# A change to a kernel

A Trainium2 kernel in raw Bass. Each change is traced through the code before it is run; then its result is given, and at the end why.

## The inputs

From the reference program:

~~~python
kernel_name = 'mk_gnn_ffn_d4_gnn_r16_bab3b4'
~~~

The reference program's inputs, by name, type and shape:

~~~text
x: float32 [625, 512]
src: int32 [20000]
dst: int32 [20000]
edge_attr_4: float32 [20000, 4]
edge_attr_8: float32 [20000, 8]
L0_gnn_W1: float32 [512, 512]
L0_gnn_b1: float32 [512]
L0_gnn_W2: float32 [512, 512]
L0_gnn_b2: float32 [512]
L0_ffn_Ws: float32 [512, 8]
L0_ffn_bs: float32 [8]
L0_ffn_W1: float32 [8, 512, 128]
L0_ffn_b1: float32 [8, 128]
L0_ffn_W2: float32 [8, 128, 512]
L0_ffn_b2: float32 [8, 512]
L1_gnn_W_up0: float32 [128, 128]
L1_gnn_W_up1: float32 [128, 128]
L1_gnn_W_mlp1: float32 [8, 64]
L1_gnn_W_mlp2: float32 [64, 64]
L1_gnn_W_mlp3: float32 [64, 64]
L1_gnn_W_mlp4: float32 [64, 512]
L1_gnn_W_out0: float32 [256, 128]
L1_gnn_W_out1: float32 [256, 128]
L1_ffn_W1: float32 [128, 512]
L1_ffn_b1: float32 [128]
L1_ffn_W2: float32 [128, 128]
L1_ffn_b2: float32 [128]
L1_ffn_W3: float32 [512, 128]
L1_ffn_b3: float32 [512]
L2_gnn_W: float32 [512, 1024]
L2_gnn_b: float32 [512]
L2_ffn_W_ih: float32 [4, 2048, 512]
L2_ffn_W_hh: float32 [4, 2048, 512]
L2_ffn_b_ih: float32 [4, 2048]
L2_ffn_b_hh: float32 [4, 2048]
L2_ffn_W_sel: float32 [4, 1536]
L2_ffn_b_sel: float32 [4]
L3_gnn_W_l: float32 [512, 512]
L3_gnn_b_l: float32 [512]
L3_gnn_W_r: float32 [512, 512]
L3_gnn_gamma: float32 [512]
L3_gnn_beta: float32 [512]
L3_ffn_w_q: float32 [512, 512]
L3_ffn_keys: float32 [8, 256, 2, 32]
L3_ffn_weight_down_embed: float32 [4096, 512]
L3_ffn_weight_up_embed: float32 [4096, 512]
~~~

## The kernel

This version passes the check below. Parts that the changes do not touch are left out, as marked.

~~~python
from contextlib import ExitStack
import numpy as np
import concourse.bass as bass
from concourse import mybir
F32 = mybir.dt.float32
F16 = mybir.dt.float16
BF16 = mybir.dt.bfloat16
I32 = mybir.dt.int32
U32 = mybir.dt.uint32
ALU = mybir.AluOpType
ACT = mybir.ActivationFunctionType
X_AXIS = mybir.AxisListType.X
ds = bass.ds
N = 625
D = 512
NT, TN = 5, 125
KC = D // 128
E = 20000
TE = 125
ET = E // TE
UNIT = 2 * TE
# ... lines 22 to 28 stand in the diff
HALVES = ((0, 313), (313, 312))
BANK = 512
EXPERTS, EXPERT_F = 8, 128
MUL, HIDDEN, RADIAL = 128, 64, 8
SILU_2MOM = 1.679177
CELLS, GATES = 4, 4 * D
CELL_COLS = 2 * KC * GATES
PAIRS = CELLS * CELLS
# ... lines 37 to 80 left out
def stage_graph(nc, src_in, dst_in, dst_rows_in, iota, ident, ones, src_i, dst_f, adj, count, dis, rcount, bounds, more):
    RING = UT
    SETS = 3
    with ExitStack() as ctx:
# ... lines 85 to 102 left out
        best = sb("vote_best", [2 * GROUPS, 1], F32)
# ... lines 104 to 119 left out
        with nc.psum_tensor("ps_adj", [128, 8 * BANK], F32) as ps:
            with nc.Block() as block:
# ... lines 122 to 134 left out
                def _(v):
# ... lines 136 to 142 left out
                    v.sem_inc(ready, 1)
# ... lines 144 to 157 left out
                    v.sem_inc(ready, 1)
                    v.wait_ge(zeroed, 1)
                    link(nc.vector.tensor_reduce(best[:], ps[0:2 * GROUPS, VOTES * BANK:VOTES * BANK + UNITS], X_AXIS, ALU.max))
                    v.sem_inc(ready, 1)
# ... lines 162 to 168 left out
                    v.sem_inc(ready, 1)
                    for j in range(NT):
                        first, units = bound(v, j, 0, UNITS - 1), bound(v, GROUPS + j, 1, UNITS)
                        with v.Fori(0, units) as i:
                            unit = nc.s_assert_within(first + i, 0, UNITS - 1, skip_runtime_bounds_check_because="first + count is at most the number of units")
                            for r in range(RING):
                                v.wait_ge(used[j], i * RING + (r + 1))
                                nc.vector.tensor_scalar(hot_s[r][:], iota_h[0:TE, :], src_f[:, ds(unit * RING + r, 1)], None, ALU.is_equal).then_inc(hots[j], 1)
                                nc.vector.tensor_scalar(hot_d[r][:], iota_h[0:TE, j * TN:(j + 1) * TN], dst_f[:, ds(unit * RING + r, 1)], None, ALU.is_equal).then_inc(hots[j], 1)
# ... lines 178 to 182 left out
                    v.sem_inc(ready, 1)
# ... lines 184 to 189 left out
                def _(a):
                    a.wait_ge(ready, 4)
                    for j in range(NT):
# ... lines 193 to 195 left out
                        nc.scalar.copy(adj[:, 0:4, j * TN:(j + 1) * TN], ps[0:TN, at:at + 4 * TN].rearrange("p (s n) -> p s n", s=4)).then_inc(moved, 1)
                        nc.scalar.copy(adj[:, 4, j * TN:(j + 1) * TN], ps[0:TN, at + BANK:at + BANK + TN]).then_inc(moved, 1)
# ... lines 198 to 200 left out
                def _(pe):
                    pe.wait_ge(ready, 2)
                    nc.tensor.transpose(ps[0:2 * GROUPS, VOTES * BANK:VOTES * BANK + UNITS], votes[:], ident[0:UNITS, 0:UNITS]).then_inc(zeroed, 1)
# ... lines 204 to 231 left out
def stage_layernorm(nc, tag, ident, x, xn, xt=None, chunk=None, tiles=NT):
    chunk = chunk or (lambda c: slice(c * 128, (c + 1) * 128))
    with ExitStack() as ctx:
# ... lines 235 to 240 left out
        ps = [ctx.enter_context(nc.psum_tensor(f"{tag}_ps{b}", [128, BANK], F32)) for b in range(2)]
# ... lines 242 to 281 left out
def stage_aggregate(nc, tag, src, adj, out_t):
    with ExitStack() as ctx:
        ps = [ctx.enter_context(nc.psum_tensor(f"{tag}_ps{b}", [128, BANK], F32)) for b in range(4)]
# ... lines 285 to 309 left out
def stage_gcn_project(nc, tag, z_t, w, bias, dis, out, x):
    with ExitStack() as ctx:
        tmp = [ctx.enter_context(nc.sbuf_tensor(f"{tag}_tmp{b}", [TN, D], F32)) for b in range(2)]
        ps = [ctx.enter_context(nc.psum_tensor(f"{tag}_ps{b}", [128, BANK], F32)) for b in range(2)]
# ... lines 314 to 361 left out
def layer_experts(nc, x, ident, ones, ws, bs, w1, b1, w2, b2):
    with ExitStack() as ctx:
        def sb(name, shape, dt=F32):
            return ctx.enter_context(nc.sbuf_tensor(name, shape, dt))
        xn, xt = sb("moe_xn", [TN, NT, D]), sb("moe_xt", [128, KC, N])
# ... lines 367 to 377 left out
        S = {k: new_semaphore(nc, "moe_" + k) for k in ("step", "no_made", "lg_ready", "neg_ready", "exp_ready", "h_raw", "h_ready", "y_ready", "y_used", "g_turned", "g_moved")}
# ... lines 379 to 456 left out
def stage_edge_mlp(nc, feats_in, w1_in, w2_in, w3_in, h3_dram):
    CH = 500
    ROUNDS = E // CH // 4
    with ExitStack() as ctx:
# ... lines 461 to 466 left out
        ps = [[ctx.enter_context(nc.psum_tensor(f"mlp_ps{b}{l}", [128, BANK], F32)) for l in range(3)] for b in range(2)]
# ... lines 468 to 522 left out
def stage_up(nc, xt, up, up0_in, up1_in, up_dram):
    with ExitStack() as ctx:
        w0 = ctx.enter_context(nc.sbuf_tensor("up_w0", [MUL, MUL], F32))
        w1 = ctx.enter_context(nc.sbuf_tensor("up_w1", [MUL, MUL], F32))
        ps = [ctx.enter_context(nc.psum_tensor(f"up_ps{b}", [128, BANK], F32)) for b in range(NT)]
# ... lines 528 to 546 left out
def stage_jobs(nc, iota, bounds, table, first_table, first_count):
    ROW0 = NT
    with ExitStack() as ctx:
# ... lines 550 to 555 left out
        with nc.Block() as block:
            @block.vector
            def _(v):
                link = linker(v, step)
                first = lambda j: b[:, j:j + 1]
# ... lines 561 to 632 left out
def add_messages(nc, v, S, msg, acc, i, offset):
    v.wait_ge(S["acc"], i + 1)
    for b in range(2):
        part = msg[:, ds(offset + b * BANK, BANK)]
        last = nc.vector.tensor_tensor(part, acc[b][0:TN, :], part, ALU.add)
# ... lines 638 to 647 left out
    S = {k: new_semaphore(nc, f"{tag}_{k}") for k in ("tpw", "hot", "dot", "ws0", "out", "vec", "acc", "added", "idx", "seen", "cleared", "h3_in", "ready", "summed")}
    return S, [new_semaphore(nc, f"{tag}_snd_in{a}") for a in range(UT)]
def stage_first_messages(nc, up_dram, h3_dram, B, first_table, first_count, msg):
    S, snd_in = message_semaphores(nc, "fm")
# ... lines 652 to 694 left out
def stage_message_out(nc, tag, msg, wo0_in, wo1_in, ident, x, out, tiles):
    with ExitStack() as ctx:
# ... lines 697 to 704 left out
        with nc.Block() as block:
# ... lines 706 to 723 left out
            def _(a):
                for i, t in enumerate(tiles):
                    if i >= 2:
                        a.wait_ge(ready, i - 1)
                    for b in range(2):
                        k = 2 * i + b
                        a.wait_ge(turned, k + 1)
                        nc.scalar.copy(mt[i % 2][:, 4 * b:4 * b + 4, :], ps_t[k % 4][:, 0:4 * TN].rearrange("p (c n) -> p c n", c=4)).then_inc(moved, 1)
# ... lines 732 to 738 left out
def layer_tensor_product(nc, x, x_first, ident, src_in, dst_in, bounds, whh, msg, attrs_in, feats_in, up0_in, up1_in, w1_in, w2_in, w3_in, w4_in,
                         wo0_in, wo1_in, up_dram, h3_dram):
    at = [0]
    def spare(parts, cols, dt=F32):
# ... lines 743 to 746 left out
    for k, cols, dt in (("idx", 1, I32), ("snd", D, F32), ("hot", TN, F32), ("ws0", MUL, F32), ("dot", MUL, F32), ("m", 1024, F32)):
# ... lines 748 to 750 left out
    with ExitStack() as ctx:
# ... lines 752 to 754 left out
        xt = spare(128, 4 * N).rearrange("p (c n) -> p c n", c=4)
# ... lines 756 to 781 left out
def layer_ode(nc, x, x_first, ident, ones, B, src_msg, w1t_in, b1_in, w2t_in, b2_in, b2_row_in, w3_in, w3t_in, b3_in, b3_row_in, whh_in, whh):
# ... lines 783 to 785 left out
    UN = 4
    CHUNK = GATES // 2
    with ExitStack() as ctx:
# ... lines 789 to 793 left out
        xn, xt = sb("ode_xn", [TN, 1, D]), spare(top, KC * TN).rearrange("p (c n) -> p c n", c=KC)
# ... lines 795 to 808 left out
        part, psum_b = sb("ode_part", [128, 1]), sb("ode_p", [128, 1])
# ... lines 810 to 815 left out
        BUSY, BUSY_A, BUSY_B = 2, 384, 320
# ... lines 817 to 822 left out
        S = {k: new_semaphore(nc, "ode_" + k) for k in ("step", "made", "b3_wide", "ps", "ps_z0", "setup", "a", "b", "wa", "wu", "wz", "zb", "p", "s", "out", "outused")}
# ... lines 824 to 875 left out
        def quarters(ps, w, col, start, stop):
            for j in range(4):
                m = nc.tensor.matmul(ps[32 * j:32 * j + 32, 0:1], w[:, 32 * j:32 * j + 32], col, start=start, stop=stop, skip_group_check=True)
            return m
        def busy(cols, rounds=BUSY):
            for _ in range(rounds):
                for j in range(4):
                    nc.tensor.matmul(ps_busy[32 * j:32 * j + 32, 0:cols], busy_w[:, 32 * j:32 * j + 32], busy_x[:, 0:cols], start=True, stop=True, skip_group_check=True)
# ... lines 884 to 886 left out
        def sum_piece(a, b, third):
            lo_col, hi_col = THIRDS[third]
            for lo, hi in NODE_QUARTERS:
                m = nc.tensor.matmul(acc[b][lo:hi, lo_col:hi_col], B["hot"][a][:, lo:hi], B["m"][a][:, b * BANK + lo_col:b * BANK + hi_col],
                                     start=(a == 0 and third == 0), stop=(a == UT - 1), skip_group_check=True)
            if (b, third) == (1, 2):
                m.then_inc(M["acc" if a else "summed"], 1)
        def weight_piece(a, third):
            lo_col, hi_col = THIRDS[third]
            for lo, hi in EDGE_QUARTERS:
                m = nc.tensor.matmul(ps_w[a][lo:hi, lo_col:hi_col], B["h3"][:, a * TE + lo:a * TE + hi], B["w4"][:, lo_col:hi_col],
                                     start=True, stop=True, skip_group_check=True)
# ... lines 899 to 908 stand in the diff
                weight_piece(0, n - 18)
            else:
                busy(cols + MORE)
        def job_gap(pe, i, r, s):
            if (r, s) == (0, 1):
                pe.wait_ge(M["vec"], i * UT + 2)
                pe.sem_inc(M["ready"], 1)
                busy(EVENT_GAP, 1)
            elif (r, s) == (2, 1):
                pe.wait_ge(M["vec"], i * UT + (UT + 1))
                pe.sem_inc(M["ready"], 1)
                busy(EVENT_GAP, 1)
            elif (r, s) == (2, 2):
                pe.wait_ge(M["h3_in"], i * 16 + 32)
                pe.sem_inc(M["ready"], 1)
                busy(EVENT_GAP, 1)
            elif (r, s) == (3, 2):
                pe.wait_ge(M["added"], i + 2)
                pe.sem_inc(M["ready"], 1)
                busy(EVENT_GAP, 1)
            else:
                busy(BANK, 1)
        def steps_tensor(pe, i, fill, gap):
            for r in range(UN):
                k = i * (4 * UN) + 4 * r
                b = b_col[r]
                for s in range(4):
                    fill(6 * r + (0, 2, 3, 4)[s], BUSY_A)
                    pe.wait_ge(S["a"], k + (s + 1))
                    quarters(ps_a, w2t, a_col[:], False, True).then_inc(S["wa"], 1)
                    if s == 0:
                        pe.wait_ge(S["zb"], i * (2 * UN) + (2 * r + 1))
                        quarters(ps_u, ident, zh[:], True, False)
                        fill(6 * r + 1, BUSY_B)
                    elif s == 1:
                        quarters(ps_u, ident, zh[:], True, False)
                        pe.wait_ge(S["zb"], i * (2 * UN) + (2 * r + 2))
                        quarters(ps_z, m0_parts, ones16[:], False, False)
                        quarters(ps_z, mt_sixth, b[:, 0:1], False, False)
                        gap(r, s)
                    elif s == 2:
                        quarters(ps_u, ident, zf[:], True, False)
                        quarters(ps_z, mt_third, b[:, 1:2], False, False)
                        gap(r, s)
                    else:
                        quarters(ps_z, mt_third, b[:, 2:3], False, False)
                        fill(6 * r + 5, BUSY_B)
                    pe.wait_ge(S["b"], k + (s + 1))
                    if s < 3:
                        quarters(ps_u, mt_full if s == 2 else mt_half, b[:, s:s + 1], False, True).then_inc(S["wu"], 1)
                    else:
                        quarters(ps_z, mt_sixth, b[:, 3:4], False, True).then_inc(S["wz"], 1)
                    quarters(ps_a, b2_parts, ones16[:], True, False)
# ... lines 962 to 976 left out
        def step_sum(v, i, r):
            b = b_col[r]
            v.wait_ge(S["b"], i * (4 * UN) + (4 * r + 4))
            nc.vector.scalar_tensor_tensor(part[:], b[:, 1:2], 2.0, b[:, 0:1], ALU.mult, ALU.add).then_inc(S["s"], 1)
            v.wait_ge(S["s"], i * UN + (r + 1))
            nc.vector.scalar_tensor_tensor(psum_b[:], b[:, 2:3], 2.0, part[:], ALU.mult, ALU.add).then_inc(S["p"], 1)
            v.wait_ge(S["p"], i * UN + (r + 1))
            nc.vector.tensor_tensor(sums[:, ds(i * UN + (r + 1), 1)], psum_b[:], b[:, 3:4], ALU.add).then_inc(S["out"], 1)
        with nc.Block() as block:
            @block.sync
            def _(sp):
                with sp.Fori(0, SHADOW + 1) as i:
                    tile = table_load(sp, table, 0, i, ET - UT)
                    sp.wait_ge(M["tpw"], i * UT + UT)
                    sp.dma_start(B["h3"][0:HIDDEN, :], h3_dram[:, ds(tile * TE, UNIT)]).then_inc(M["h3_in"], 16)
# ... lines 992 to 996 left out
            def _(pe):
                for _ in range(8):
                    busy(BANK)
                pe.sem_inc(M["tpw"], UT)
# ... lines 1001 to 1010 left out
            def _(a):
                nc.scalar.activation(warm[:], b2[:], ACT.Tanh)
                with a.Fori(0, SHADOW) as i:
                    steps_scalar(a, i)
            @block.vector
            def _(v):
# ... lines 1017 to 1020 left out
                v.sem_inc(M["vec"], UT)
                v.sem_inc(M["added"], 1)
                v.sem_inc(S["out"], UN)
                with v.Fori(0, SHADOW) as i:
# ... lines 1025 to 1030 left out
                    step_sum(v, i, 2)
                    add_messages(nc, v, M, msg, acc, i, offset)
                    edge_products(nc, v, M, snd_in, B, ps_w, i, 1, tile, column)
                    step_sum(v, i, 3)
        with nc.Block() as block:
# ... lines 1036 to 1042 stand in the diff
                    steps_scalar(a, i)
            @block.vector
            def _(v):
                with v.Fori(SHADOW, STEPS // UN) as i:
                    for r in range(UN):
                        step_sum(v, i, r)
            split_weights(nc, block, ctx, whh_in, whh)
        with nc.Block() as block:
            @block.vector
            def _(v):
# ... lines 1053 to 1058 left out
                assert a_buf is sums
                link(nc.vector.tensor_scalar(sums[:], sums[:], DT / 6, None, ALU.mult))
                v.sem_inc(S["setup"], 1)
# ... lines 1062 to 1074 left out
def split_weights(nc, block, ctx, whh_in, whh):
    PIECE = 512
# ... lines 1077 to 1085 left out
    def _(sp):
        sp.sem_inc(scaled, 2)
        with sp.Fori(0, CELLS) as s:
            for m in range(PIECES):
                sp.wait_ge(scaled, s * PIECES + (m + 1))
                c, part = m // (GATES // PIECE), m % (GATES // PIECE)
                sp.dma_start(raw[m % 2][:], whh_in[:, ds((s * KC + c) * GATES + part * PIECE, PIECE)]).then_inc(piece_in[m % 2], 16)
    @block.gpsimd
    def _(g):
        with g.Fori(0, CELLS) as s:
            for m in range(PIECES):
# ... lines 1097 to 1100 left out
                g.sem_inc(seen, 1)
                nc.gpsimd.tensor_scalar(big[:], raw[m % 2][:], 64.0, None, ALU.mult).then_inc(scaled, 1)
                g.wait_ge(scaled, s * PIECES + (m + 3))
                g.sem_inc(seen, 1)
                nc.gpsimd.tensor_copy(hi, big[:]).then_inc(step, 1)
                g.wait_ge(step, k + 1)
                g.sem_inc(seen, 1)
                nc.gpsimd.tensor_tensor(rest[:], big[:], hi, ALU.subtract).then_inc(step, 1)
                g.wait_ge(step, k + 2)
                g.sem_inc(seen, 1)
                nc.gpsimd.tensor_scalar(rest[:], rest[:], 2048.0, None, ALU.mult).then_inc(step, 1)
                g.wait_ge(step, k + 3)
                g.sem_inc(seen, 1)
                nc.gpsimd.tensor_copy(lo, rest[:]).then_inc(step, 1)
def stage_mean_project(nc, tag, xt, z_t, w_self, w_mean, bias, rcount, h):
    with ExitStack() as ctx:
        tmp = [ctx.enter_context(nc.sbuf_tensor(f"{tag}_tmp{b}", [TN, D], F32)) for b in range(2)]
        ps = [ctx.enter_context(nc.psum_tensor(f"{tag}_ps{b}", [128, BANK], F32)) for b in range(4)]
# ... lines 1119 to 1139 left out
def stage_add(nc, tag, x, parts):
    step = new_semaphore(nc, tag + "_added")
    with nc.Block() as block:
        @block.vector
        def _(v):
            link = linker(v, step)
            for part in parts:
                for i in range(NT):
                    last = nc.vector.tensor_tensor(x[:, i, :], x[:, i, :], part[:, i, :], ALU.add)
                link(last)
def layer_mean(nc, x, ident, adj, rcount, w_in, b_in):
    with ExitStack() as ctx:
# ... lines 1152 to 1154 left out
        xn, xt, z_t = sb("sage_xn", [TN, NT, D]), sb("sage_xt", [128, KC, N]), sb("sage_zt", [128, KC, N])
# ... lines 1156 to 1161 left out
QUADS = CELLS * 16
BLOCKS, BLOCK = 3, 156
EARLY = N - BLOCKS * BLOCK
def stage_input_gates(nc, xt, wih_in, bias_a_in, bias_b_in, bias, scale, xg):
    STORE = 2 * KC
    with ExitStack() as ctx:
# ... lines 1168 to 1172 left out
        ps = [ctx.enter_context(nc.psum_tensor(f"ig_ps{b}", [128, BANK], F32)) for b in range(4)]
        S = {k: new_semaphore(nc, "ig_" + k) for k in ("ready", "moved", "bias", "bias_in")}
# ... lines 1175 to 1177 left out
        with nc.Block() as block:
# ... lines 1179 to 1187 left out
            def _(a):
                for l in range(groups):
                    a.wait_ge(S["moved"], STORE * (l + 1))
                    a.dma_start(xg[l // 2, l % 2, :, 0:EARLY, :], out[l % 2][:]).then_inc(stored[l % 2], 16)
# ... lines 1192 to 1205 left out
            def _(v):
                nc.vector.memset(scale[:], 0.5).then_inc(S["bias"], 1)
                v.wait_ge(S["bias"], 1)
                nc.vector.memset(scale[:].rearrange("p (s q) -> p s q", s=CELLS)[:, :, 2 * KC:3 * KC], 1.0).then_inc(S["bias"], 1)
# ... lines 1210 to 1212 left out
                for k in range(QUADS):
# ... lines 1214 to 1217 left out
                    nc.vector.tensor_scalar(out[l % 2][:, :, u], ps[k % 4][:, 0:EARLY], bias[:, k:k + 1], scale[:, k:k + 1], ALU.add, ALU.mult).then_inc(S["moved"], 1)
def stage_input_logits(nc, xt, wselx, bsel, xsel):
    with ExitStack() as ctx:
        ps = [ctx.enter_context(nc.psum_tensor(f"il_ps{b}", [128, BANK], F32)) for b in range(2)]
        ready, step = (new_semaphore(nc, "il_" + k) for k in ("ready", "step"))
        with nc.Block() as block:
            @block.tensor
            def _(pe):
                for b, (at, n) in enumerate(HALVES):
                    for c in range(KC):
                        m = nc.tensor.matmul(ps[b][0:CELLS, 0:n], wselx[:, c, :], xt[:, c, at:at + n], start=(c == 0), stop=(c == KC - 1))
                m.then_inc(ready, 1)
            @block.vector
            def _(v):
                link = linker(v, step)
                link(nc.vector.memset(xsel[:], 0.0))
                link(nc.vector.memset(xsel[0:CELLS + 1, :], 1.0))
                v.wait_ge(ready, 1)
                for b, (at, n) in enumerate(HALVES):
                    last = nc.vector.tensor_scalar(xsel[0:CELLS, at:at + n], ps[b][0:CELLS, 0:n], bsel[:], None, ALU.add)
                link(last)
# ... lines 1239 to 1246 stand in the diff
    with ExitStack() as ctx:
        def sb(name, shape, dt=F32):
            return ctx.enter_context(nc.sbuf_tensor(name, shape, dt))
        xgb = sb("xg_buf", [128, UN, CELLS * 16])
        xg0 = sb("xg_first", [128, 16])
# ... lines 1252 to 1254 left out
        ccur = act[:, IFG:IFG + KC]
        out_tanh = sb("out_gate_tanh", [128, KC])
        parts = sb("input_and_forget_part", [128, 2 * KC])
        gsb = sb("gate_rows", [128, D])
        ok, tc = sb("out_gate", [128, KC]), sb("tanh_c", [128, KC])
        wgated = sb("wsel_out_gate", [128, KC, PAIRS])
        xcol = sb("xsel_now", [128, UN])
        late_w, late_out = sb("late_w", [128, KC * 128]), sb("late_out", [128, BLOCK, GROUP])
# ... lines 1263 to 1276 stand in the diff
            def _(sp):
                sp.dma_start(xg0[:].rearrange("p (h e) -> p h e", h=2), xg[0, :, :, 0, :].rearrange("h p e -> p h e")).then_inc(S["xg0_in"], 16)
                def load_gates(g, token):
                    for h in range(2):
                        sp.dma_start(xgb[:, g, :].rearrange("p (s h e) -> p s h e", s=CELLS, h=2)[:, :, h, :], xg[:, h, :, ds(token, 1), :].rearrange("s p t e -> p s (t e)")).then_inc(xg_in[g], 16)
                def load_late(g, quad):
                    cols = slice(g * PER * 128, (g + 1) * PER * 128)
                    sp.dma_start(late_w[:, cols], wih_in[ds(quad, 1), :, cols].rearrange("j k m -> k (j m)")).then_inc(late_in[g], 16)
                def gates_of_next_turn(i, g):
                    sp.wait_ge(S["xg_used"], i * UN + (g + 1))
# ... lines 1287 to 1289 left out
                    load_late(g, 0)
                sp.sem_inc(S["late_stored"], 16)
                with sp.Fori(0, BLOCKS) as o:
                    with sp.Fori(0, QUADS // GROUP) as group:
                        with sp.Fori(0, GROUP) as u:
# ... lines 1295 to 1301 stand in the diff
                    with sp.Fori(QUADS, TURNS - 1) as r:
                        for g in range(UN):
                            gates_of_next_turn(o * TURNS + r, g)
                    sp.wait_ge(S["late_stored"], o * (2 * QUADS) + (2 * QUADS + 16))
                    for g in range(UN):
                        gates_of_next_turn(o * TURNS + (TURNS - 1), g)
                with sp.Fori(BLOCKS * TURNS, LOOPS - 1) as i:
                    for g in range(UN):
                        gates_of_next_turn(i, g)
                for g in range(UN):
                    sp.wait_ge(late_in[g], 16 * (BLOCKS * QUADS + 1))
# ... lines 1313 to 1321 stand in the diff
                def cell(k):
                    v.wait_ge(S["acted"], k + 1)
                    nc.vector.scalar_tensor_tensor(parts[:], act[:, 0:2 * KC], 1.0, act[:, 2 * KC:4 * KC], ALU.add, ALU.mult).then_inc(S["fi"], 1)
                    v.wait_ge(S["fi"], k + 1)
                    nc.vector.scalar_tensor_tensor(ccur, parts[:, KC:2 * KC], 0.5, parts[:, 0:KC], ALU.mult, ALU.add).then_inc(S["c_ready"], 1)
                    v.wait_ge(S["out_acted"], k + 1)
                    nc.vector.tensor_scalar(ok[:], out_tanh[:], 1.0, 1024.0, ALU.add, ALU.mult).then_inc(S["o"], 1)
                    nc.vector.scalar_tensor_tensor(wgated[:], out_tanh[:].unsqueeze(2).broadcast_to([128, KC, PAIRS]), 1.0, wsel[:, 0:KC, :], ALU.add, ALU.mult).then_inc(S["w_ready"], 1)
                    v.wait_ge(S["o"], k + 1)
                    v.sem_inc(S["seen_v"], 1)
                    v.wait_ge(S["tanh_c"], k + 1)
                    nc.vector.tensor_tensor(hcur[:], ok[:], tc[:], ALU.mult).then_inc(S["h_made"], 1)
                    nc.vector.tensor_tensor(hpair[:, :, 2], ok[:], tc[:], ALU.mult).then_inc(S["h_made"], 1)
                    v.wait_ge(S["h_made"], k * 2 + 2)
                    nc.vector.tensor_tensor(hpair[:, :, 3], hcur[:], hpair[:, :, 2], ALU.subtract).then_inc(S["hp_ready"], 1)
                def choose(k):
                    v.wait_ge(S["logits"], k)
                    nc.vector.tensor_reduce(hits[:], psl[0:1, 0:PAIRS].rearrange("p (e o) -> p e o", e=CELLS), X_AXIS, ALU.min).then_inc(S["best"], 1)
# ... lines 1340 to 1349 stand in the diff
                def turn(i):
                    for q in range(UN):
                        step(i * UN + (q + 1))
                        choose(i * UN + (q + 2))
                with v.Fori(0, BLOCKS) as o:
                    with v.Fori(0, QUADS // GROUP) as group:
                        with v.Fori(0, GROUP) as u:
                            quad = v.snap(group * GROUP + u)
# ... lines 1358 to 1364 stand in the diff
                with v.Fori(BLOCKS * TURNS, LOOPS - 1) as i:
                    turn(i)
                last = (LOOPS - 1) * UN
                for q in range(UN):
                    step(last + q + 1)
# ... lines 1370 to 1372 left out
            def _(a):
                def cell(k):
                    a.wait_ge(S["gates"], k + 1)
                    nc.scalar.activation(act[:, 0:IFG], psc[:, 0:IFG], ACT.Tanh).then_inc(S["acted"], 1)
                    a.wait_ge(S["out_gate"], k + 1)
                    nc.scalar.activation(out_tanh[:], psq[:, 0:KC], ACT.Tanh).then_inc(S["out_acted"], 1)
                    a.wait_ge(S["c_ready"], k + 1)
                    nc.scalar.activation(tc[:], ccur, ACT.Tanh, scale=0.5).then_inc(S["tanh_c"], 1)
                cell(0)
                with a.Fori(0, LOOPS) as i:
                    for q in range(UN):
                        k = i * UN + (q + 1)
                        a.wait_ge(S["best"], k)
                        a.sem_inc(S["seen_a"], 1)
# ... lines 1387 to 1393 stand in the diff
                            with a.Else():
                                move(2)
                        with a.Else():
                            with a.If(s < 1 << 24):
                                move(1)
# ... lines 1399 to 1401 left out
            @block.gpsimd
            def _(g):
                nc.gpsimd.tensor_copy(xcol[:], xsel[:, 1:1 + UN]).then_inc(S["kept"], 1)
                g.wait_ge(S["h_made"], 1)
                nc.gpsimd.tensor_copy(hist[:, 0:1, :], hcur[:]).then_inc(S["kept"], 1)
# ... lines 1407 to 1429 stand in the diff
            @block.tensor
            def _(pe):
                pe.wait_ge(S["init"], 6)
                pe.wait_ge(S["xg0_in"], 16)
                for q in range(UN):
                    pe.wait_ge(xg_in[q], 32)
                    pe.wait_ge(late_in[q], 16)
# ... lines 1437 to 1443 stand in the diff
                        pe.wait_ge(S["c_ready"], k)
                        for c in range(KC):
                            nc.tensor.matmul(psl[0:1, 0:PAIRS], ccur[:, c:c + 1], wsel[:, KC + c, :], start=False, stop=False, skip_group_check=True)
                        pe.wait_ge(S["w_ready"], k)
                        pe.sem_inc(S["seen_pe"], 1)
                        pe.wait_ge(S["tanh_c"], k)
                        for c in range(KC):
                            m = nc.tensor.matmul(psl[0:1, 0:PAIRS], tc[:, c:c + 1], wgated[:, c, :], start=False, stop=(c == KC - 1), skip_group_check=True)
                        m.then_inc(S["logits"], 1)
                        def products(e, part, c, out, lo, hi, start):
                            for j in range(4):
                                at = e * CELL_COLS + (part * KC + c) * GATES + j * D
                                m = nc.tensor.matmul(out[32 * j:32 * j + 4, :], hpair[:, c, 2 - 2 * part:6 - 2 * part], whh[:, at + lo:at + hi],
# ... lines 1457 to 1489 stand in the diff
                            with pe.Else():
                                recurrent(2)
                        with pe.Else():
                            with pe.If(s < 1 << 24):
                                recurrent(1)
                            with pe.Else():
                                recurrent(0)
                        def turn(out, block_no, last):
                            for j in range(4):
                                m = nc.tensor.matmul(out[32 * j:32 * j + 32, :], gsb[:, block_no * 128 + 32 * j:block_no * 128 + 32 * j + 32], gsel[:, int(block_no == 1), :],
# ... lines 1500 to 1526 stand in the diff
        turned, used = new_semaphore(nc, "ho_turned"), new_semaphore(nc, "ho_used")
        with nc.Block() as block:
            @block.tensor
            def _(pe):
# ... lines 1531 to 1541 left out
def layer_lstm(nc, x, ident, whh, wih_in, bih_in, bhh_in, wsel_h_in, wsel_x_in, bsel_in, pairs_in, gsel_in, xg):
    with ExitStack() as ctx:
        def sb(name, shape):
            return ctx.enter_context(nc.sbuf_tensor(name, shape, F32))
        wcell, bsel, gsel = sb("l_wcell", [128, 2 * KC, CELLS]), sb("l_bsel", [CELLS, 1]), sb("l_gsel", [128, 2, KC])
        wsel, pairs = sb("l_wsel", [128, 2 * KC, PAIRS]), sb("l_pairs", [128, PAIRS])
        xt = sb("l_xt", [128, KC, N])
        bias, scale = sb("l_bias", [128, QUADS]), sb("l_scale", [128, QUADS])
        with nc.sbuf_tensor("l_xn", [TN, NT, D], F32) as xn:
            stage_layernorm(nc, "l_ln", ident, x, xn, xt)
        stage_input_gates(nc, xt, wih_in, bih_in, bhh_in, bias, scale, xg)
# ... lines 1553 to 1558 left out
        with nc.Block() as block:
            @block.vector
            def _(v):
                link = linker(v, step)
                for c in range(2 * KC):
                    last = nc.vector.tensor_tensor(wsel[:, c, :].rearrange("p (e o) -> p e o", e=CELLS), wcell[:, c, :].unsqueeze(2).broadcast_to([128, CELLS, CELLS]),
# ... lines 1565 to 1569 left out
def layer_batchnorm(nc, x, ident, adj, rcount, wl_in, bl_in, wr_in, gamma_in, beta_in):
    with ExitStack() as ctx:
# ... lines 1572 to 1575 left out
        xn, xt, z_t, h = sb("bn_xn", [TN, NT, D]), sb("bn_xt", [128, KC, N]), sb("bn_zt", [128, KC, N]), sb("bn_h", [TN, NT, D])
# ... lines 1577 to 1584 left out
        ps = [ctx.enter_context(nc.psum_tensor(f"bn_ps{b}", [128, BANK], F32)) for b in range(2)]
        made, ready, step, squared, summed, rooted = (new_semaphore(nc, "bn_" + k) for k in ("made", "ready", "step", "squared", "summed", "rooted"))
        with nc.Block() as block:
# ... lines 1588 to 1608 left out
            def _(v):
# ... lines 1610 to 1620 left out
                for i in range(NT):
                    last = nc.vector.tensor_tensor(sq[:, i, :], h[:, i, :], r[:], ALU.mult)
                link(last)
                for i in range(NT):
                    last = nc.vector.tensor_tensor(h[:, i, :], sq[:, i, :], beta[:], ALU.add)
                link(last)
                for i in range(NT):
                    last = nc.vector.scalar_tensor_tensor(sq[:, i, :], h[:, i, :], 0.0, xn[:, i, :], ALU.max, ALU.add)
                link(last)
        stage_add(nc, "bn", x, [sq])
def layer_peer(nc, x, ident, wq_in, keys_in, wd_in, wu_in):
    with ExitStack() as ctx:
# ... lines 1633 to 1636 left out
        xn, xt, qt = sb("pe_xn", [TN, NT, D]), sb("pe_xt", [128, KC, N]), sb("pe_qt", [128, KC, N])
# ... lines 1638 to 1667 left out
        S = {k: new_semaphore(nc, "pe_" + k) for k in ("sims", "neg", "exp", "heads", "joined", "gated", "down", "gelu", "turned", "wt", "out", "added", "seen", "cleared")}
# ... lines 1669 to 1769 left out
def build(nc, a, out, stages=STAGES):
# ... lines 1771 to 1774 left out
    with ExitStack() as ctx:
# ... lines 1776 to 1778 left out
        ident, ones = sb("ident", [128, 128]), sb("ones", [128, 1])
# ... lines 1780 to 1810 left out
        msg, x_first = messages.enter_context(nc.sbuf_tensor("messages", [TN, GROUPS * 1024], F32)), messages.enter_context(nc.sbuf_tensor("x_first", [TN, 1, D], F32))
# ... lines 1812 to 1892 left out
~~~

## The check

Each version is built for the chip and then run in the instruction-level simulator with its race detector on. The run must end, and the outputs must be finite and agree with the reference within bounds. A version can fail by a data race, a semaphore race, a deadlock, NaN or inf, wrong values, a read of memory that it has not written, or a refusal by the build. The simulator fills memory that was never written with NaN and refuses most reads of bytes that still belong to an earlier tile.

## Change 1, to the kernel above

~~~diff
--- before.py
+++ after.py
@@ -22,7 +22,7 @@
 UNITS = E // UNIT
 UT = UNIT // TE
 GROUPS = NT + 1
-SHADOW = 100
+SHADOW = UNITS + NT
 JOBS = NT * UNITS
 FIRST_JOBS = UNITS + JOBS - (SHADOW - 1)
 LN_EPS = 1e-5
@@ -899,10 +899,12 @@
             if third == 2:
                 m.then_inc(M["tpw"], 1)
         def job_slot(n, cols):
-            if n < 6:
-                sum_piece(0, n // 3, n % 3)
-            elif n < 9:
-                weight_piece(1, n - 6)
+            if n == 0:
+                return
+            elif n < 7:
+                sum_piece(0, (n - 1) // 3, (n - 1) % 3)
+            elif n < 10:
+                weight_piece(1, n - 7)
             elif 12 <= n < 18:
                 sum_piece(1, (n - 12) // 3, n % 3)
             elif 18 <= n < 21:
@@ -1036,7 +1038,7 @@
             @block.tensor
             def _(pe):
                 with pe.Fori(SHADOW, STEPS // UN) as i:
-                    steps_tensor(pe, i, lambda n, cols: busy(cols), lambda r, s: None)
+                    steps_tensor(pe, i, lambda n, cols: busy(cols) if n else None, lambda r, s: None)
             @block.scalar
             def _(a):
                 with a.Fori(SHADOW, STEPS // UN) as i:
@@ -1239,8 +1241,7 @@
 def stage_lstm(nc, whh, xt, wih_in, bias, scale, xg, xsel, pairs, wsel, ident, gsel, hist):
     UN = 2
     LOOPS = (N - 1) // UN
-    AHEAD = 2
-    FIRST = 2 * 128
+    FIRST = 3 * 128
     IFG = 3 * KC
     assert 1 + LOOPS * UN == N
     TURNS, PER, GROUP = BLOCK // UN, KC // UN, 2 * KC
@@ -1263,14 +1264,14 @@
         xg_groups = xg.rearrange("s h p t e -> (s h) p t e")
         hits = sb("best_hits", [1, CELLS], mybir.dt.uint8)
         code = hits[:].bitcast(I32)
-        psg = ctx.enter_context(nc.psum_tensor("ps_rows", [128, CELLS * FIRST], F32))
-        psf, pso = (ctx.enter_context(nc.psum_tensor(n, [128, BANK], F32)) for n in ("ps_rows_forget", "ps_rows_out"))
+        psg = ctx.enter_context(nc.psum_tensor("ps_rows", [128, CELLS - 1, BANK], F32))
+        pso = ctx.enter_context(nc.psum_tensor("ps_rows_out", [128, CELLS, 128], F32))
         psc, psq, psl = (ctx.enter_context(nc.psum_tensor(n, [128, BANK], F32)) for n in ("ps_gates", "ps_out_gate", "ps_logits"))
         ps_late = ctx.enter_context(nc.psum_tensor("ps_late", [128, BANK], F32))
         xg_in = [new_semaphore(nc, f"xg_in{g}") for g in range(UN)]
         late_in = [new_semaphore(nc, f"late_in{g}") for g in range(UN)]
         S = {k: new_semaphore(nc, "lstm_" + k) for k in (
-            "xg0_in", "init", "c_ready", "o", "w_ready", "h_made", "hp_ready", "logits", "best", "rows_first", "rows_forget", "rows_out", "evac_a", "evac_f", "evac_o",
+            "xg0_in", "init", "c_ready", "o", "w_ready", "h_made", "hp_ready", "logits", "best", "rows_first", "rows_out", "evac_a", "evac_o",
             "gates", "out_gate", "acted", "out_acted", "fi", "tanh_c", "kept", "seen_v", "seen_a", "seen_g", "seen_pe", "xg_used", "late_used", "late_moved", "late_stored")}
         with nc.Block() as block:
             @block.sync
@@ -1295,7 +1296,7 @@
                             quad = sp.snap(group * GROUP + u)
                             for g in range(UN):
                                 gates_of_next_turn(o * TURNS + quad, g)
-                                sp.wait_ge(S["late_used"], o * (UN * QUADS) + quad * UN + (g + 1))
+                                sp.wait_ge(S["late_used"], o * (UN * TURNS) + quad * UN + (g + 1))
                                 load_late(g, quad + 1)
                         sp.wait_ge(S["late_moved"], o * QUADS + group * GROUP + GROUP)
                         sp.dma_start(xg_groups[ds(group, 1), :, ds(o * BLOCK + EARLY, BLOCK), :].rearrange("q p t e -> p (q t) e"), late_out[:]).then_inc(S["late_stored"], 16)
@@ -1313,9 +1314,8 @@
             @block.vector
             def _(v):
                 nc.vector.memset(hpair[:], 0.0).then_inc(S["init"], 1)
-                for b in range(2):
-                    nc.vector.memset(psg[:, b * BANK:(b + 1) * BANK], 0.0).then_inc(S["init"], 1)
-                nc.vector.memset(psf[:], 0.0).then_inc(S["init"], 1)
+                for b in range(CELLS - 1):
+                    nc.vector.memset(psg[:, b, :], 0.0).then_inc(S["init"], 1)
                 nc.vector.memset(pso[:], 0.0).then_inc(S["init"], 1)
                 nc.vector.memset(ccur, 0.0).then_inc(S["init"], 1)
                 v.wait_ge(S["init"], 6)
@@ -1340,10 +1340,6 @@
                 def step(k):
                     v.wait_ge(S["kept"], k * 2)
                     v.sem_inc(S["seen_v"], 1)
-                    v.wait_ge(S["rows_forget"], k)
-                    nc.vector.tensor_copy(gsb[:, 256:384], psf[:, 0:128]).then_inc(S["evac_f"], 1)
-                    v.wait_ge(S["rows_out"], k)
-                    nc.vector.tensor_copy(gsb[:, 384:512], pso[:, 0:128]).then_inc(S["evac_o"], 1)
                     cell(k)
                 cell(0)
                 choose(1)
@@ -1358,7 +1354,7 @@
                             turn(v.snap(o * TURNS + quad))
                             v.wait_ge(S["late_stored"], o * (2 * QUADS) + group * 16 + 16)
                             v.sem_inc(S["seen_v"], 1)
-                            v.wait_ge(S["late_used"], o * (UN * QUADS) + quad * UN + UN)
+                            v.wait_ge(S["late_used"], o * (UN * TURNS) + quad * UN + UN)
                             nc.vector.tensor_scalar(late_out[:, :, ds(u, 1)].rearrange("p t e -> p (t e)"), ps_late[:, 0:BLOCK], bias[:, ds(quad, 1)], scale[:, ds(quad, 1)], ALU.add, ALU.mult).then_inc(S["late_moved"], 1)
                     with v.Fori(QUADS, TURNS) as r:
                         turn(v.snap(o * TURNS + r))
@@ -1387,7 +1383,12 @@
                         s = a.value_load(code[0:1, 0:1])
                         def move(e):
                             a.wait_ge(S["rows_first"], k)
-                            nc.scalar.copy(gsb[:, 0:FIRST], psg[:, e * FIRST:(e + 1) * FIRST]).then_inc(S["evac_a"], 1)
+                            if e < CELLS - 1:
+                                nc.scalar.copy(gsb[:, 0:FIRST], psg[:, e, 0:FIRST]).then_inc(S["evac_a"], 1)
+                            else:
+                                nc.scalar.copy(gsb[:, 0:FIRST].rearrange("p (b m) -> p b m", m=128), psg[:, :, FIRST:BANK]).then_inc(S["evac_a"], 1)
+                            a.wait_ge(S["rows_out"], k)
+                            nc.scalar.copy(gsb[:, FIRST:D], pso[:, e, :]).then_inc(S["evac_o"], 1)
                         with a.If(s < 1 << 16):
                             with a.If(s < 1 << 8):
                                 move(3)
@@ -1407,23 +1408,22 @@
                 def keep(k):
                     g.wait_ge(S["h_made"], k * 2 + 1)
                     nc.gpsimd.tensor_copy(hist[:, ds(k, 1), :], hcur[:]).then_inc(S["kept"], 1)
-                def turn(i, job):
+                def turn(i, job, ahead):
                     for q in range(UN):
                         k = i * UN + (q + 1)
                         keep(k)
                         g.wait_ge(xg_in[q], i * 32 + 64)
                         g.sem_inc(S["seen_g"], 1)
-                        if job is not None:
-                            g.wait_ge(late_in[1 - q], job * 16 + (16 + 16 * q))
-                            g.sem_inc(S["seen_g"], 1)
+                        g.wait_ge(late_in[1 - q], job * 16 + (16 + 16 * q * ahead))
+                        g.sem_inc(S["seen_g"], 1)
                         nc.gpsimd.tensor_copy(xcol[:, q:q + 1], xsel[:, ds(k + UN, 1)]).then_inc(S["kept"], 1)
                 with g.Fori(0, BLOCKS) as o:
                     with g.Fori(0, QUADS) as quad:
-                        turn(g.snap(o * TURNS + quad), g.snap(o * QUADS + quad))
+                        turn(g.snap(o * TURNS + quad), g.snap(o * QUADS + quad), 1)
                     with g.Fori(QUADS, TURNS) as r:
-                        turn(g.snap(o * TURNS + r), None)
+                        turn(g.snap(o * TURNS + r), g.snap(o * QUADS + QUADS), 0)
                 with g.Fori(BLOCKS * TURNS, LOOPS - 1) as i:
-                    turn(i, None)
+                    turn(i, BLOCKS * QUADS, 0)
                 for q in range(UN):
                     keep((LOOPS - 1) * UN + q + 1)
                     g.sem_inc(S["kept"], 1)
@@ -1437,7 +1437,7 @@
                 pe.wait_ge(S["kept"], 1)
                 nc.tensor.matmul(psc[:, 0:IFG], ident[:], xg0[:, 0:IFG], start=True, stop=True).then_inc(S["gates"], 1)
                 nc.tensor.matmul(psq[:, 0:KC], ident[:], xg0[:, IFG:16], start=True, stop=True).then_inc(S["out_gate"], 1)
-                def turn_of_two(i, block):
+                def turn_of_two(i, token):
                     for q in range(UN):
                         k = i * UN + (q + 1)
                         nc.tensor.matmul(psl[0:1, 0:PAIRS], xcol[:, q:q + 1], pairs[:], start=True, stop=False, skip_group_check=True)
@@ -1457,33 +1457,34 @@
                                                      start=start, stop=(part == 1 and c == KC - 1), skip_group_check=True)
                             return m
                         def first(e, part, c):
-                            return products(e, part, c, psg[:, e * FIRST:(e + 1) * FIRST], 0, FIRST, part == 0 and c == 0 and e % 2 == 0)
+                            if e < CELLS - 1:
+                                return products(e, part, c, psg[:, e, 0:FIRST], 0, FIRST, (part, c) == (0, 0))
+                            for b in range(CELLS - 1):
+                                m = products(e, part, c, psg[:, b, FIRST:BANK], b * 128, (b + 1) * 128, False)
+                            return m
+                        def out_gate(e, part, c):
+                            return products(e, part, c, pso[:, e, :], FIRST, D, (part, c, e) == (0, 0, 0))
                         pe.wait_ge(S["hp_ready"], k)
-                        for c in range(AHEAD):
-                            for e in range(CELLS):
-                                first(e, 0, c)
+                        for e in range(CELLS):
+                            first(e, 0, 0)
+                        for e in range(CELLS):
+                            out_gate(e, 0, 0)
                         pe.wait_ge(S["best"], k)
                         pe.sem_inc(S["seen_pe"], 1)
                         s = pe.value_load(code[0:1, 0:1])
                         def recurrent(e):
                             for part in range(2):
                                 for c in range(KC):
-                                    if (part, c) >= (0, AHEAD):
+                                    if (part, c) > (0, 0):
                                         m = first(e, part, c)
                             m.then_inc(S["rows_first"], 1)
                             for part in range(2):
                                 for c in range(KC):
-                                    m = products(e, part, c, psf[:, 0:128], 256, 384, (part, c) == (0, 0))
-                            m.then_inc(S["rows_forget"], 1)
-                            for part in range(2):
-                                for c in range(KC):
-                                    m = products(e, part, c, pso[:, 0:128], 384, 512, (part, c) == (0, 0))
+                                    if (part, c) > (0, 0):
+                                        m = out_gate(e, part, c)
                             m.then_inc(S["rows_out"], 1)
-                            for j in range(4):
-                                nc.tensor.matmul(psc[32 * j:32 * j + 32, 0:IFG], ident[:, 32 * j:32 * j + 32], xgb[:, q, e * 16:e * 16 + IFG], start=True, stop=False, skip_group_check=True)
-                            for j in range(4):
-                                m = nc.tensor.matmul(psq[32 * j:32 * j + 32, 0:KC], ident[:, 32 * j:32 * j + 32], xgb[:, q, e * 16 + IFG:(e + 1) * 16], start=True, stop=False, skip_group_check=True)
-                            m.then_inc(S["xg_used"], 1)
+                            nc.tensor.matmul(psc[:, 0:IFG], ident[:], xgb[:, q, e * 16:e * 16 + IFG], start=True, stop=False, skip_group_check=True)
+                            nc.tensor.matmul(psq[:, 0:KC], ident[:], xgb[:, q, e * 16 + IFG:(e + 1) * 16], start=True, stop=False, skip_group_check=True).then_inc(S["xg_used"], 1)
                         with pe.If(s < 1 << 16):
                             with pe.If(s < 1 << 8):
                                 recurrent(3)
@@ -1500,27 +1501,23 @@
                                                      start=False, stop=last, skip_group_check=True)
                             return m
                         def late(n):
-                            if block is not None:
-                                c = q * PER + n
-                                m = nc.tensor.matmul(ps_late[:, 0:BLOCK], late_w[:, c * 128:(c + 1) * 128], xt[:, c, ds(block * BLOCK + EARLY, BLOCK)], start=(c == 0), stop=(c == KC - 1))
-                                if n == PER - 1:
-                                    m.then_inc(S["late_used"], 1)
+                            c = q * PER + n
+                            m = nc.tensor.matmul(ps_late[:, 0:BLOCK], late_w[:, c * 128:(c + 1) * 128], xt[:, c, ds(token, BLOCK)], start=(c == 0), stop=(c == KC - 1))
+                            if n == PER - 1:
+                                m.then_inc(S["late_used"], 1)
                         pe.wait_ge(S["evac_a"], k)
                         turn(psc[:, 0:KC], 0, False)
                         turn(psc[:, 2 * KC:3 * KC], 1, False)
-                        pe.wait_ge(S["evac_f"], k)
                         turn(psc[:, KC:2 * KC], 2, True).then_inc(S["gates"], 1)
-                        late(0)
                         pe.wait_ge(S["evac_o"], k)
                         turn(psq[:, 0:KC], 3, True).then_inc(S["out_gate"], 1)
+                        late(0)
                         late(1)
-                with pe.Fori(0, BLOCKS) as o:
-                    with pe.Fori(0, QUADS) as quad:
-                        turn_of_two(pe.snap(o * TURNS + quad), o)
-                    with pe.Fori(QUADS, TURNS) as r:
-                        turn_of_two(pe.snap(o * TURNS + r), None)
-                with pe.Fori(BLOCKS * TURNS, LOOPS) as i:
-                    turn_of_two(i, None)
+                assert LOOPS == (BLOCKS + 1) * TURNS
+                with pe.Fori(0, BLOCKS + 1) as o:
+                    token = pe.snap((o + 1) % (BLOCKS + 1) * BLOCK + (EARLY - BLOCK))
+                    with pe.Fori(0, TURNS) as r:
+                        turn_of_two(pe.snap(o * TURNS + r), token)
 def stage_hist_out(nc, hist, ident, x):
     with ExitStack() as ctx:
         ps = [ctx.enter_context(nc.psum_tensor(f"ho_ps{b}", [128, BANK], F32)) for b in range(2)]
~~~

### Trace

1. The diff, in order.
- `SHADOW` goes from 100 to `UNITS + NT` = 85, which moves `FIRST_JOBS` from 381 to 396.
- `job_slot` shifts the `sum_piece(0)` slots to n = 1..6 and the `weight_piece(1)` slots to 7..9; slot 0 is empty.
- The idle filler is skipped at n = 0.
- In the LSTM, `FIRST` goes from 256 to 384. `psg` becomes three banks, `psf` goes, and `pso` holds four 128-column parts.
- The semaphores `rows_forget` and `evac_f` go. SP and DVE count `late_used` by `UN * TURNS`.
- The memsets of PSUM are re-cut.
- DVE `step(k)` loses its two evacuations; ACT `move` takes both.
- Pool `turn` always waits on `late_in`.
- PE gets new speculative products, whole-array identity matmuls, and `late` in every turn, behind `evac_o`.

2. Shadow slots. r = 0 runs fills 0, 1, 2, gap (0,1), then 3, 4, 5; r = 1 runs 6..11. `sum_piece(0)` visits (b, third) = (0,0)..(1,2) in n = 1..6, so the starting third still comes first and "summed" fires at n = 6. `weight_piece(1)` at n = 7..9 stays behind `pe.wait_ge(M["vec"], i * UT + 2)`, and its tpw increment at n = 9 precedes the h3 wait of gap (2,2). `acc` is restarted at n = 1, after the previous trip's `added` wait in gap (3,2). The waits for "summed" are left out; moving one slot inside trip i still precedes gap (2,1).

3. SHADOW = 85: UNITS = 20000/250 = 80, and 80 + 400 - 84 = 396. The table-building lines are left out, so their sizes cannot be checked.

4. PSUM space: psg 3 banks, pso 1, psc, psq, psl, ps_late 4, so 8 of 8. `init` counts hpair 1, psg 3, pso 1, ccur 1 = 6, which matches the wait.

5. Written-bits. Does expert 3 add onto stale sums? `first(e, 0, 0)` for e = 0, 1, 2 starts banks 0, 1, 2 in each of the four quadrants, and the Trainium skill (PSUM) says a first_mm clears the whole 2 KiB bank on the quadrants written. Expert 3 follows with start False into columns 384:512, finds clear bits and overwrites. `out_gate` starts only at e = 0; e = 1..3 overwrite. `recurrent` then adds the remaining seven (part, c) pairs. The arithmetic holds.

6. Row evacuation. ACT waits `rows_first` k and reads psg while PE writes pso, a different bank. It then waits `rows_out` k. PE waits `evac_a` and `evac_o` before the next turn rewrites either. For e = 3, both sides are [128, 3, 128]. gsb of turn k+1 is written after `rows_first` k+1, which PE issues after its turn k transposes. These are ordered.

7. Removed block in `step`. The old DVE copy of pso followed `v.wait_ge(S["kept"], k * 2)`, and its `evac_o` carried that, with all earlier DVE work, to PE. `evac_f` did likewise ahead of `late(0)`. Both paths to PE are gone, since ACT waits only on best, rows and its cell semaphores. What relied on them?

8. ps_late. DVE order around quad i is: step(2i+1), choose(2i+2), step(2i+2), choose(2i+3), then waits on `late_stored` and `late_used`, then `nc.vector.tensor_scalar(late_out..., ps_late[:, 0:BLOCK], ...)`, then step(2i+3). The next PE write is `late(0)` at k = 2i+3 with start=(c == 0). Before that write PE waits, of DVE's work:
- c_ready, w_ready and hp_ready from cell(2i+2);
- best 2i+3 from choose(2i+3).
All of them precede the tensor_scalar. `evac_a` and `evac_o` come from ACT, which has only best 2i+3 as its newest DVE event. For i = 0: PE at k = 3 needs choose(3), while the ps_late read of quad 0 sits after choose(3). Formerly `evac_f` 3 came from step(3), after that read. Is another wait present? PE never waits on `late_moved`, and the next cell, cell(3), feeds only turn 4. Nothing orders the read of ps_late against the write.

9. Could time alone close it? PE does many products and waits for ACT's two evacuations between best and `late(0)`, so the read often finishes first. However, DVE's wait on `late_stored`, a DMA completion, can hold the read back at a group's first quad, and no semaphore bounds that. When the two do meet, PE writes and DVE reads one bank, which the skill calls a PSUM_COLLISION.

10. xcol. PE opens turn k with the matmul on `xcol[:, q:q + 1]`, ahead of its c_ready wait. Pool writes token k in its turn k-2, making kept 2 + 2(k-2) = 2k-2. step(k-1) waits for exactly 2k-2, but its first signal to PE is now c_ready k, which comes after this matmul. At k = 3 the needed kept is 4; PE has c_ready 2 and best 2, behind step(1), so kept 2 only. Formerly `evac_o` 2 from step(2) carried kept 4. This read is also unordered with Pool's write, from turn 3 on.

11. Other places. xgb is read after c_ready k, hence after kept 2k-2 and Pool's xg_in wait; that closes. late_w is read later still. `late_used` runs 2 per turn and 156 per block, agreeing with 312 = 4 * 78 turns. The token starts are 157, 313, 469, 1, and 469 + 156 = 625 stays in bounds. The extra `late` groups in turns 64..77 have no reader. hpair, ccur and wgated are rewritten after acted or out_acted, which follow PE's reads.

12. Weighing. Values and counts agree and no cyclic wait shows. The removal of DVE's evacuations leaves two unordered pairs: Pool's xcol write against PE's read from turn 3, and DVE's ps_late read against PE's `late(0)` at the same turn. Both lie on every trip as missing order, whatever the timing. A race detector that follows semaphores should report a data race, most likely xcol or ps_late at turn 3.

Verdict before the run: it fails with a data race (chance of passing: 8 in 100).

### Result

The version failed with a data race.

~~~text
RaceCondition: Single-core race (core 0)
READ(xsel_now) without proper synchronization with prior op WRITE(xsel_now) which is Pool instruction #737, but this READ is only synchronized with Pool instructions through #735.
Prior Instruction I-7733 :  PL TensorCopy out=[dt.float32@xsel_now_set:[[2, 128], [1, 1]]] in=[dt.float32@l_xsel_set:R[Pool_tmp_7738][[625, 128], [1, 1]]]  update:S[lstm_kept]++1
Current Instruction I-7936 :  PE Matmult out=[dt.float32@ps_logits_set:[[512, 1], [1, 16]]] in=[dt.float32@l_pairs_set:[[16, 128], [1, 16]], dt.float32@xsel_now_set:[[2, 128], [1, 1]]] start_tensor_calc=True stop_tensor_calc=False tile_size=(128, 32) tile_position=(0, 0) 
~~~

## Trying a fix

Step 10 found this pair: Pool #737 is the xcol (xsel_now) copy, and the PE matmul into ps_logits knows Pool only through #735. One PE wait on "fi" from cell(k) restores step(k)'s order for xcol, step 8's ps_late, and late_w, wrongly cleared in step 11.

~~~diff
--- before.py
+++ after.py
@@ -1512,4 +1512,5 @@
                         pe.wait_ge(S["evac_o"], k)
                         turn(psq[:, 0:KC], 3, True).then_inc(S["out_gate"], 1)
+                        pe.wait_ge(S["fi"], k + 1)
                         late(0)
                         late(1)
~~~

fi k+1 follows kept 2k and the previous ps_late read. It covers late_w before late(0) and xcol before turn k+1; turn 1 has its opening waits. It needs gates k+1, already issued, and Pool turn k-1, so no cycle shows. Cell(624) supplies the final count of 625. The main risk is a fault in the shortened shadow loop or its left-out tables. Chance of passing: 83 in 100.

The patched version passed the check.

The run confirms that one wait cures the reported fault. It does not show that ps_late or late_w would each have been reported alone, and the patched version was not run on a chip. All of the change stays. Given up is the overlap of `late(0)` with the gate tanh and DVE's first product of cell(k). Moving the xcol matmul below PE's `c_ready` wait would also order xcol, but neither of the others.

## Why change 1 failed

The deciding rule, from the Trainium skill's architecture page, is that engines are ordered only through semaphores. Before the change `evac_o` k-1, raised by DVE after the `kept` wait of `step(k-1)`, reached PE before turn k opened. `evac_f` k did the same for `late(0)`, with DVE's read of ps_late and Pool's `late_in` wait behind it. A chip could read a stale column if Pool is delayed, for instance in its `xg_in` wait; not run.

The trace in hindsight. The trace's forecast was right. Steps 7 and 10 decided it, with the reported pair and the right counts.

Step 11 is false at "late_w is read later still": `late(0)` of turn k needs Pool's `late_in` wait of turn k-1, known at `kept` 2k, but PE then holds only 2k-2 through `c_ready` k. From turn 3, `late_w` was a third unordered pair.

Step 12 is false at "leaves two unordered pairs", since late_w makes three, and at "Both lie on every trip": xcol starts at turn 3, and DVE reads ps_late in only 64 of the 78 trips of each of the first three blocks, and not in the fourth.

By the code the patched version has neither the ps_late nor the late_w fault, since `late(0)` follows `fi` k+1 from `cell(k)`. Neither was reported. Steps 2 and 3 rested partly on left-out lines.

To carry over. When an evacuation moves to another engine, whether its semaphore is kept or removed, list which earlier waits and accesses of the old engine reached the consumer through that semaphore, and check that another path still orders each buffer that relied on them.
